# A change to a kernel

A Trainium2 kernel in Tile. Each change is traced through the code before it is run; then its result is given, and at the end why.

## The inputs

From the reference program:

~~~python
kernel_name = 'mk_xattn_ffn_d2_seqx_r4_4ac187'
~~~

The reference program's inputs, by name, type and shape:

~~~text
x: float32 [4, 1024, 256]
ctx_1024: float32 [4, 64, 256]
L0_xattn_conv_w: float32 [4, 256, 256]
L0_xattn_conv_b: float32 [256]
L0_ffn_routing_W: float32 [8, 256]
L0_ffn_expert_bias: float32 [8]
L0_ffn_sW1: float32 [256, 128]
L0_ffn_sb1: float32 [128]
L0_ffn_sW2: float32 [128, 256]
L0_ffn_sb2: float32 [256]
L0_ffn_rW1: float32 [8, 256, 128]
L0_ffn_rb1: float32 [8, 128]
L0_ffn_rW2: float32 [8, 128, 256]
L0_ffn_rb2: float32 [8, 256]
L1_xattn_Wq: float32 [256, 1024]
L1_xattn_bq: float32 [1024]
L1_xattn_Wk: float32 [256, 1024]
L1_xattn_bk: float32 [1024]
L1_xattn_Wv: float32 [256, 1024]
L1_xattn_bv: float32 [1024]
L1_xattn_Wo: float32 [1024, 256]
L1_xattn_bo: float32 [256]
L1_ffn_Wr: float32 [256, 8]
L1_ffn_W1: float32 [8, 256, 384]
L1_ffn_W2: float32 [8, 384, 256]
L1_ffn_W3: float32 [8, 256, 384]
~~~

## The kernel

This version passes the check below. Parts that the changes do not touch are left out, as marked.

~~~python
import math
from contextlib import ExitStack
import concourse.bass as bass
import concourse.tile as tile
from concourse import mybir
from concourse._compat import with_exitstack
from concourse.masks import make_identity
F32 = mybir.dt.float32
I32 = mybir.dt.int32
AF = mybir.ActivationFunctionType
ALU = mybir.AluOpType
AX = mybir.AxisListType
P = 128
B, T, D = 4, 1024, 256
NC = D // P
S = 64
GT = 4
GN = GT * P
E = 8
CONV = 512
RATE = 4
COMP = S // RATE
HEADS, HD = 16, 64
HP = HEADS // 2
HK = HEADS * S
HID = 384
NH = HID // P
EPS = 1e-5
OFF_M, OFF_VO = 0, NC * HK
OFF_W3, OFF_W2, EXPERT = NC * HID, 2 * NC * HID, 2 * NC * HID + NH * D
SLOT = max(OFF_VO + HP * D, 2 * EXPERT)
WHY = "worked out from counts, which cannot leave these bounds"
N = B * T
CAP = N + P
TILES = (2 * N + E * (P - 1)) // P
SPARE = TILES - 2 * N // P
ROWS = E * CAP + SPARE * P
EXTRA = (0, 4)
def interleave(main, side):
    for _ in main:
        next(side, None)
    for _ in side:
        pass
@with_exitstack
def kernel_body(
    ctx: ExitStack,
    tc: tile.TileContext,
    x: bass.AP,
# ... lines 49 to 73 left out
):
    nc = tc.nc
    const = ctx.enter_context(tc.tile_pool(name="const", bufs=1))
    xpool = ctx.enter_context(tc.tile_pool(name="xres", bufs=1))
    bigpool = ctx.enter_context(tc.tile_pool(name="big", bufs=1))
    small = ctx.enter_context(tc.tile_pool(name="small", bufs=2))
    ps_mm = ctx.enter_context(tc.tile_pool(name="ps_mm", bufs=6, space=bass.MemoryType.PSUM))
    ps_o = ctx.enter_context(tc.tile_pool(name="ps_o", bufs=2, space=bass.MemoryType.PSUM))
    route = ctx.enter_context(tc.tile_pool(name="route", bufs=1))
    w0_stack = ctx.enter_context(ExitStack())
    wpool = w0_stack.enter_context(tc.tile_pool(name="w0", bufs=1))
    a_stack = w0_stack.enter_context(ExitStack())
    work0 = a_stack.enter_context(tc.tile_pool(name="work0", bufs=2))
    big = bigpool.tile([P, B * SLOT], F32, tag="big", name="big")
    def att(b, lo, n, parts=slice(None)):
        at = b * SLOT + lo
        return big[parts, at : at + n]
    def spare(b, lo, n):
        return att(b, OFF_VO + lo, n)
    class Scratch:
        def __init__(self, b):
            self.b, self.at = b, 0
        def tile(self, shape, dtype, tag, name):
            dims = dict(zip("abc", shape[1:]))
            ap = spare(self.b, self.at, math.prod(dims.values()))[: shape[0]]
            self.at += math.prod(dims.values())
            return ap.rearrange(f"p ({' '.join(dims)}) -> p {' '.join(dims)}", **dims)
    def mm_tile(name):
        return ps_mm.tile([P, GN], F32, tag="mm", name=name)
    def o_tile(name):
        return ps_o.tile([P, D], F32, tag="o", name=name)
    xres = [[xpool.tile([P, GT, D], F32, tag=f"x{b}{h}", name=f"x_{b}_{h}") for h in range(2)] for b in range(B)]
    rows = x.rearrange("b (h j p) d -> b h p j d", h=2, p=P)
    xs_tiles = {}
    def load_group(b, h):
        xs = work0.tile([P, GT, D], F32, tag="xs", name=f"xs_{b}_{h}", bufs=3)
        lo, end = (COMP, CONV) if h == 0 else (CONV + S, T)
        full = (GT - 1) * P
        nc.sync.dma_start(xs[:, : GT - 1, :], x[b, lo : lo + full, :].rearrange("(j p) d -> p j d", p=P))
        nc.sync.dma_start(xs[: end - lo - full, GT - 1, :], x[b, lo + full : end, :])
        if h == 1:
            nc.sync.dma_start(xs[P - S :, GT - 1, :], mem[b])
        nc.sync.dma_start(xres[b][h], rows[b, h])
        xs_tiles[b, h] = xs
    l0_order = [(b, 1) for b in range(B)] + [(b, 0) for b in range(B)]
    for k in range(3):
        load_group(*l0_order[k])
    w1_0 = wpool.tile([P, E, NC, P], F32, tag="w1_0", name="w1_0")
    w2_0 = wpool.tile([P, E, D], F32, tag="w2_0", name="w2_0")
    b2_0 = wpool.tile([P, E, D], F32, tag="b2_0", name="b2_0")
    sw1 = work0.tile([P, NC, P], F32, tag="sw1", name="sw1", bufs=1)
    sw2 = work0.tile([P, D], F32, tag="sw2", name="sw2", bufs=1)
    sb2_r = work0.tile([1, D], F32, tag="sb2_r", name="sb2_r", bufs=1)
    b1_c = work0.tile([P, E + 1], F32, tag="b1_c", name="b1_c", bufs=1)
    sb1_c = b1_c[:, E:]
    rw_0 = work0.tile([P, NC, E], F32, tag="rw_0", name="rw_0", bufs=1)
    eb_0 = work0.tile([P, E], F32, tag="eb_0", name="eb_0", bufs=1)
# ... lines 131 to 136 left out
    ident = const.tile([P, P], F32, tag="ident", name="ident")
    make_identity(nc, ident)
    neg_half = const.tile([P, GT], F32, tag="neg_half", name="neg_half")
    nc.gpsimd.memset(neg_half, -0.5)
    half_c = const.tile([P, 2 * B * GT * 2], F32, tag="half_c", name="half_c")
    nc.gpsimd.memset(half_c, 0.5)
    before = const.tile([P, E, E], F32, tag="before", name="before")
# ... lines 144 to 146 left out
    wr_1 = const.tile([P, NC, E], F32, tag="wr_1", name="wr_1")
    nc.scalar.dma_start(wr_1, Wr.rearrange("(c p) e -> p c e", p=P))
    bo_bc = const.tile([P, D], F32, tag="bo_bc", name="bo_bc")
    nc.scalar.dma_start(bo_bc, bo.partition_broadcast(P))
    zeros_c = const.tile([P, D // 8], F32, tag="zeros", name="zeros")
    nc.gpsimd.memset(zeros_c, 0.0)
    zeros = zeros_c.unsqueeze(1).to_broadcast([P, 8, D // 8])
    ones = const.tile([P, P], F32, tag="ones", name="ones")
    nc.gpsimd.memset(ones, 1.0)
    tri = const.tile([P, P], F32, tag="tri", name="tri")
# ... lines 157 to 160 left out
    cap_c = const.tile([P, GT, E], F32, tag="cap_c", name="cap_c")
    for e in range(E):
        nc.gpsimd.memset(cap_c[:, :, e : e + 1], float(e * CAP))
    tile_i = const.tile([P, TILES], I32, tag="tile_i", name="tile_i")
    nc.gpsimd.iota(tile_i, [[1, TILES]], base=0, channel_multiplier=0)
    tile_n = const.tile([P, TILES], F32, tag="tile_n", name="tile_n")
    nc.gpsimd.tensor_copy(tile_n, tile_i)
    row_i = const.tile([P, 1], I32, tag="row_i", name="row_i")
    nc.gpsimd.iota(row_i, [[0, 1]], base=0, channel_multiplier=1)
    row_n = const.tile([P, 1], F32, tag="row_n", name="row_n")
    nc.gpsimd.tensor_copy(row_n, row_i)
    token_i = const.tile([P, 2 * B, GT], I32, tag="token_i", name="token_i")
    nc.gpsimd.iota(token_i.rearrange("p g j -> p (g j)"), [[P, 2 * B * GT]], base=0, channel_multiplier=1)
    last_rstd = []
    def ln_begin(src, parts, name):
        stats = small.tile([P, GT, 6], F32, tag="stats", name=f"stats_{name}")
        mv = small.tile([P, GT, 2], F32, tag="mv", name=f"mv_{name}", bufs=4)
        ve = small.tile([P, GT], F32, tag="ve", name=f"ve_{name}", bufs=4)
        rstd = small.tile([P, GT], F32, tag="rstd", name=f"rstd_{name}", bufs=4)
        n = len(parts)
        if min(parts) < P:
            nc.vector.memset(mv, 0.0)
        for j, p in enumerate(parts):
            nc.vector.bn_stats(stats[:p, j, :], src[:p, j, :])
            nc.vector.bn_aggr(mv[:p, j, :], stats[:p, j, :])
        nc.vector.tensor_scalar_add(ve[:, :n], mv[:, :n, 1], EPS)
        last_rstd.append(nc.gpsimd.tensor_tensor(rstd[:, :n], ve[:, :n], neg_half[:, :n], ALU.pow))
        return mv, rstd
    def ln_end(dst, src, parts, name, state, on_act=False):
        mv, rstd = state
        n = len(parts)
        if on_act:
            shift = small.tile([P, GT], F32, tag="shift", name=f"shift_{name}", bufs=4)
            nc.vector.scalar_tensor_tensor(shift[:, :n], mv[:, :n, 0], -1.0, rstd[:, :n], ALU.mult, ALU.mult)
            for j, p in enumerate(parts):
                nc.scalar.activation(
                    dst[:p, j, :], src[:p, j, :], AF.Identity, bias=shift[:p, j : j + 1], scale=rstd[:p, j : j + 1]
                )
            return
        for j, p in enumerate(parts):
            nc.vector.tensor_scalar(
                dst[:p, j, :], src[:p, j, :], mv[:p, j, 0:1], rstd[:p, j : j + 1], ALU.subtract, ALU.mult
            )
    def layernorm(dst, src, parts, name):
        ln_end(dst, src, parts, name, ln_begin(src, parts, name))
    def transposed(xn, name, pool, tag="xnT"):
        xnT = pool.tile([P, NC, GN], F32, tag=tag, name=f"xnT_{name}")
        for c in range(NC):
            tr = mm_tile(f"tr_{name}_{c}")
            for j in range(GT):
                nc.tensor.transpose(tr[:, j * P : (j + 1) * P], xn[:, j, c * P : (c + 1) * P], ident)
            nc.scalar.copy(xnT[:, c, :], tr)
        return xnT
    def gate_logits(xnT, w, name):
        ps = mm_tile(f"gl_{name}")
        for j in range(GT):
            for c in range(NC):
                nc.tensor.matmul(
                    ps[:, j * E : (j + 1) * E],
                    xnT[:, c, j * P : (j + 1) * P],
                    w[:, c, :],
                    start=(c == 0),
                    stop=(c == NC - 1),
                )
        return ps[:, : GT * E].rearrange("p (j e) -> p j e", e=E)
    def top2(a, name, each):
        gt = small.tile([P, GT, E, E], F32, tag="gt", name=f"gt_{name}", bufs=1)
        eq = small.tile([P, GT, E, E], F32, tag="eq", name=f"eq_{name}", bufs=1)
        sel = small.tile([P, GT, E], F32, tag="sel", name=f"sel_{name}")
# ... lines 230 to 239 left out
        return sel
    def unordered(inst, group):
        tc.declare_no_dep(inst.ins, group=group, reason="disjoint rows")
        tc.add_to_no_dep_group(group, inst.ins)
    class Layer:
        def __init__(self, n, offsets, pool):
            self.n, self.pool = n, pool
            self.extra = EXTRA[n]
            self.xsorted = tc.dram_tile([ROWS, D + self.extra], F32, name=f"xsorted{n}")
            if self.extra:
                self.pos = self.keep([P, TILES], "pos")
                self.pads = self.keep([P, self.extra], "pads")
                nc.gpsimd.memset(self.pads, 0.0)
            else:
                self.ysorted = tc.dram_tile([TILES * P, D], F32, name=f"ysorted{n}")
                self.yrow = self.keep([P, 2 * B, GT, 2], "yrow", I32)
            self.choice = self.keep([P, 2 * B, GT, 2, E], "choice")
            self.row_of = self.keep([P, 2 * B, GT, 2], "row_of")
            self.logit = self.keep([P, 2 * B, GT, 2], "logit")
            if n == 0:
                self.weight = self.keep([P, 2 * B, GT, 2], "weight")
            self.first, self.offset = self.keep([1, TILES], "first", I32), self.keep([1, TILES], "offset", I32)
            self.behind = self.keep([1, E], "behind", I32)
            self.taken = [self.keep([P, E], "taken")]
            nc.gpsimd.memset(self.taken[0], 0.0)
            self.last_off = sum(offsets)
            self.off_c = self.keep([1, E], "off_c")
            for e in range(E):
                nc.gpsimd.memset(self.off_c[:, e : e + 1], float((offsets + [0])[e]))
        def zero_spare(self):
            for k in range(SPARE):
                self.zero_rows(E * CAP + k * P)
        def keep(self, shape, name, dtype=F32):
            return self.pool.tile(shape, dtype, tag=f"{name}{self.n}", name=f"{name}{self.n}")
        def zero_rows(self, at):
            rows = self.xsorted[at : at + P, :] if isinstance(at, int) else self.xsorted[bass.ds(at, P), :]
            dma = nc.sync.dma_start(rows[:, :D].rearrange("p (k d) -> p k d", k=8), zeros)
            unordered(dma, f"scatter{self.n}")
            if self.extra:
                unordered(nc.sync.dma_start(rows[:, D:], self.pads), f"scatter{self.n}")
    def route_group(layer, g, lg, xn, name):
        each = layer.choice[:, g]
        sel = top2(lg, name, each)
        yield
        cum = small.tile([P, GT, E], F32, tag="cum", name=f"cum_{name}")
        total = layer.keep([P, E], f"taken_{g}_")
        taken = layer.taken[-1]
        nc.vector.tensor_copy(cum[:, 0, :], taken)
        for j in range(GT):
            nc.vector.tensor_tensor(cum[:, j + 1, :] if j < GT - 1 else total, cum[:, j, :], sel[:, j, :], ALU.add)
        layer.taken.append(total)
        l2 = small.tile([P, GT, 2, E], F32, tag="l2", name=f"l2_{name}", bufs=1)
        nc.vector.tensor_tensor(l2, each, lg.unsqueeze(2).to_broadcast([P, GT, 2, E]), ALU.mult)
        nc.vector.tensor_reduce(layer.logit[:, g], l2, AX.X, ALU.add)
        ps = o_tile(f"rank_{name}")[:, : GT * E]
        nc.tensor.matmul(ps, tri, sel.rearrange("p j e -> p (j e)"), start=True, stop=False)
        nc.tensor.matmul(ps, ones, cum.rearrange("p j e -> p (j e)"), start=False, stop=True)
        yield
        place = small.tile([P, GT, E], F32, tag="place", name=f"place_{name}")
        nc.vector.tensor_tensor(place, ps.rearrange("p (j e) -> p j e", e=E), cap_c, ALU.add)
        mine = small.tile([P, GT, 2, E], F32, tag="mine", name=f"mine_{name}", bufs=1)
        nc.vector.tensor_tensor(mine, each, place.unsqueeze(2).to_broadcast([P, GT, 2, E]), ALU.mult)
        nc.vector.tensor_reduce(layer.row_of[:, g], mine, AX.X, ALU.add)
        slot = small.tile([P, GT, 2], I32, tag="slot", name=f"slot_{name}", bufs=3)
        nc.vector.tensor_copy(slot, layer.row_of[:, g])
        yield
        for j in range(GT):
            with tc.issue_after(last_rstd[-1].ins):
                for k in range(2):
                    dma = nc.gpsimd.indirect_dma_start(
                        out=layer.xsorted,
                        out_offset=bass.IndirectOffsetOnAxis(ap=slot[:, j, k : k + 1], axis=0),
                        in_=xn[:, j, : D + layer.extra],
                        in_offset=None,
                    )
                    unordered(dma, f"scatter{layer.n}")
            yield
    def combine(layer, g, j, pool):
        xg = xres[g // 2][g % 2]
        for k in range(2):
            y = pool.tile([P, D], F32, tag="yk", name=f"yk{layer.n}_{g}{j}{k}", bufs=6)
            with tc.issue_after(last_rstd[-1].ins):
                nc.gpsimd.indirect_dma_start(
                    out=y,
                    out_offset=None,
                    in_=layer.ysorted,
                    in_offset=bass.IndirectOffsetOnAxis(ap=layer.yrow[:, g, j, k : k + 1], axis=0),
                )
            nc.vector.scalar_tensor_tensor(
                xg[:, j, :], y, layer.weight[:, g, j, k : k + 1], xg[:, j, :], ALU.mult, ALU.add
            )
    layer0 = Layer(0, [NC * P] * (E - 1), route)
    def expert_weights():
        lastrow = spare(1, 0, E * P).rearrange("p (e f) -> p e f", e=E)
        nc.sync.dma_start(lastrow, rW1[:, D - 1, :].partition_broadcast(P))
        for c in range(NC):
            nc.sync.dma_start(w1_0[:, :, c, :], rW1[:, c * P : (c + 1) * P, :].rearrange("e p f -> p e f"))
        tr = o_tile("b1r")[:E, :P]
        nc.tensor.transpose(tr, b1_c[:, :E], ident)
        b1r = spare(1, E * P, P)[:E]
        nc.scalar.copy(b1r, tr)
        yield
        nc.sync.dma_start(w2_0, rW2.rearrange("e p d -> p e d"))
        nc.sync.dma_start(b2_0, rb2.partition_broadcast(P))
        with tc.issue_after(last_rstd[-1].ins):
            for c in range(NC):
                nc.gpsimd.tensor_tensor(w1_0[:, :, c, :], w1_0[:, :, c, :], lastrow, ALU.subtract)
            nc.gpsimd.dma_start(w1_0[P - 1 :, :, NC - 1, :], b1r)
    def l0_memory(i):
        b, h = l0_order[i]
        xs = xs_tiles[b, h]
        parts = [P] * (GT - 1) + [P - COMP if h == 0 else P - S]
        state = ln_begin(xs, parts, f"m{i}")
        yield
        ln_end(xs, xs, parts, f"m{i}", state, on_act=True)
    def l0_norm(i):
        b, h = l0_order[i]
        xg, xs = xres[b][h], xs_tiles.pop((b, h))
        nc.vector.tensor_tensor(xg, xg, xs, ALU.add)
        xn = work0.tile([P, GT, D], F32, tag="xn", name=f"xn_a{i}", bufs=3)
        state = ln_begin(xg, [P] * GT, f"a{i}")
        yield
        ln_end(xn, xg, [P] * GT, f"a{i}", state, on_act=True)
        ready[0, i] = (xn, transposed(xn, f"a{i}", work0))
    def l0_logits(i):
        xn, xnT = ready.pop((0, i))
        gl = gate_logits(xnT, rw_0, f"a{i}")
        nc.gpsimd.memset(xn[:, :, D - 1 :], 1.0)
        ps = mm_tile(f"h_a{i}")
        for c in range(NC):
            nc.tensor.matmul(ps, sw1[:, c, :], xnT[:, c, :], start=(c == 0), stop=(c == NC - 1))
        sig = work0.tile([P, GN], F32, tag="sig", name=f"sig_a{i}")
        nc.scalar.activation(sig, ps, AF.Sigmoid, bias=sb1_c)
        ready[0, i] = (xn, gl, ps, sig)
    def l0_route(i):
        b, h = l0_order[i]
        xn, gl, ps, sig = ready.pop((0, i))
        lg = small.tile([P, GT, E], F32, tag="lg", name=f"lg_a{i}")
        nc.vector.tensor_tensor(lg, gl, eb_0.unsqueeze(1).to_broadcast([P, GT, E]), ALU.add)
        hT = work0.tile([P, GN], F32, tag="hT", name=f"hT_a{i}")
        nc.vector.scalar_tensor_tensor(hT, ps, sb1_c, sig, ALU.add, ALU.mult)
        ready[0, i] = hT
        yield
        yield from route_group(layer0, 2 * b + h, lg, xn, f"a{i}")
    def l0_shared(i):
        b, h = l0_order[i]
        xg, hT = xres[b][h], ready.pop((0, i))
# ... lines 387 to 395 left out
        for po, both in sums:
            yield
            nc.vector.tensor_tensor(both, po, both, ALU.add)
    def l0_weights():
        n = 2 * B * GT * 2
        lg = layer0.logit.rearrange("p g j k -> p (g j k)")
        w = layer0.weight.rearrange("p g j k -> p (g j k)")
        na, g, s, z, q = (small.tile([P, n], F32, tag=t, name=f"{t}_w", bufs=1) for t in ("na", "g", "s", "z", "q"))
        nc.vector.scalar_tensor_tensor(na, lg, -1.0, lg, ALU.mult, ALU.min)
        nc.scalar.activation(g, na, AF.Sigmoid)
        nc.vector.tensor_scalar(s, g, -1.0, 2.0, ALU.mult, ALU.add)
        nc.vector.reciprocal(s, s)
        nc.vector.tensor_tensor(s, s, g, ALU.mult)
        nc.vector.tensor_tensor(z, s, s, ALU.mult)
        nc.vector.tensor_scalar(q, z, 1.0 / 17.0, None, ALU.mult)
        for k in range(15, 1, -2):
            nc.vector.scalar_tensor_tensor(q, q, 1.0 / k, z, ALU.add, ALU.mult)
        nc.vector.scalar_tensor_tensor(q, q, 1.0, s, ALU.add, ALU.mult)
        nc.vector.tensor_scalar(na, lg, 0.0, None, ALU.max)
        nc.vector.scalar_tensor_tensor(q, q, 2.0, na, ALU.mult, ALU.add)
        nc.gpsimd.tensor_tensor(w, q, half_c, ALU.pow)
    def load_values(tab, i, n, top, engines):
        _, vals = nc.values_load_multi_w_load_instructions(
            tab[:, i : i + n], engines=engines, min_val=0, max_val=top, skip_runtime_bounds_check_because=WHY
        )
        return {i + k: v for k, v in enumerate(vals)}
    PE, DVE, SP = mybir.EngineType.PE, mybir.EngineType.DVE, mybir.EngineType.SP
    def l0_tiles(pool, table):
        first, offset = table
        step = 8
        rows, offs = {}, {}
        w1 = w1_0.rearrange("p e c f -> p (e c f)")
        w2 = w2_0.rearrange("p e d -> p (e d)")
        b2 = b2_0.rearrange("p e d -> p (e d)")
        pairs = [range(i, min(i + 2, TILES)) for i in range(0, TILES, 2)]
        def fetch(q):
            i = pairs[q][0]
            if i % step == 0:
                n = min(step, TILES - i)
                rows.update(load_values(first, i, n, ROWS - P, [SP]))
                offs.update(load_values(offset, i, n, layer0.last_off, [PE, DVE]))
            xt = pool.tile([P, 2, D], F32, tag="xt", name=f"xt0_{q}", bufs=5)
            for k, i in enumerate(pairs[q]):
                nc.sync.dma_start(xt[:, k, :], layer0.xsorted[bass.ds(rows[i], P), :])
            return xt
        def turn(q, xt):
            n = len(pairs[q])
            tr = mm_tile(f"xtr0_{q}")
            for k in range(n):
                for c in range(NC):
                    at = (k * NC + c) * P
                    nc.tensor.transpose(tr[:, at : at + P], xt[:, k, c * P : (c + 1) * P], ident)
            xT = pool.tile([P, 2, NC, P], F32, tag="xT", name=f"xT0_{q}", bufs=3)
            nc.scalar.copy(xT[:, :n].rearrange("p k c t -> p (k c t)"), tr[:, : n * D])
            return xT
        def up(q, xT):
            n = len(pairs[q])
            ps = o_tile(f"h0_{q}")[:, : n * P]
            for k, i in enumerate(pairs[q]):
                for c in range(NC):
                    w = w1[:, bass.ds(offs[i] + c * P, P)]
# ... lines 457 to 459 left out
            sig = pool.tile([P, 2 * P], F32, tag="usig", name=f"usig0_{q}")
            u = pool.tile([P, 2 * P], F32, tag="u", name=f"u0_{q}")
# ... lines 462 to 464 left out
        def down(q, u):
            n = len(pairs[q])
            tr = o_tile(f"utr0_{q}")[:, : n * P]
            for k in range(n):
                nc.tensor.transpose(tr[:, k * P : (k + 1) * P], u[:, k * P : (k + 1) * P], ident)
            uT = pool.tile([P, 2 * P], F32, tag="uT", name=f"uT0_{q}")
            nc.scalar.copy(uT[:, : n * P], tr)
            return uT
        def out_(q, uT):
            n = len(pairs[q])
            po = mm_tile(f"yo0_{q}")
            y = pool.tile([P, 2, D], F32, tag="y", name=f"y0_{q}", bufs=3)
            for k, i in enumerate(pairs[q]):
                nc.tensor.matmul(
                    po[:, k * D : (k + 1) * D],
                    uT[:, k * P : (k + 1) * P],
                    w2[:, bass.ds(offs[i], D)],
                    start=True,
                    stop=True,
                )
            for k, i in enumerate(pairs[q]):
                nc.vector.tensor_tensor(y[:, k, :], po[:, k * D : (k + 1) * D], b2[:, bass.ds(offs[i], D)], ALU.add)
            at = pairs[q][0] * P
            dst = layer0.ysorted[at : at + n * P, :].rearrange("(k p) d -> p k d", p=P)
            nc.sync.dma_start(dst, y[:, :n, :])
        ahead, last = 4, len(pairs)
        xts = {q: fetch(q) for q in range(ahead)}
        xTs = {q: turn(q, xts.pop(q)) for q in range(2)}
        uTs = {}
        for q in range(last + 1):
            if q + ahead < last:
                xts[q + ahead] = fetch(q + ahead)
            if q < last:
                u = up(q, xTs.pop(q))
            if q > 0:
                out_(q - 1, uTs.pop(q - 1))
            if q + 2 < last:
                xTs[q + 2] = turn(q + 2, xts.pop(q + 2))
            if q < last:
                uTs[q] = down(q, u)
    def project(ctxT, w, bT, dst, name):
        for pr in range(HP):
            ps = mm_tile(f"{name}_{pr}")[:, :D]
            for c in range(NC):
                nc.tensor.matmul(
                    ps, w[:, c, pr * P : (pr + 1) * P], ctxT[:, c, :], start=(c == 0), stop=(c == NC - 1)
                )
            nc.scalar.activation(dst[:, pr, :], ps, AF.Identity, bias=bT[:, pr : pr + 1])
            yield
    def setup_keys(pool, ctxT, wk, wq, biases):
        kT = pool.tile([P, HP, B * S], F32, tag="kvT", name="kT")
        yield from project(ctxT, wk, biases[:, 1, :], kT, "k")
        last = pool.tile([P, HP, 1], F32, tag="last", name="last")
# ... lines 518 to 539 left out
    def setup_values(pool, ctxT, wv, wo, biases):
        vT = pool.tile([P, HP, B * S], F32, tag="kvT", name="vT")
# ... lines 542 to 564 left out
    def at_prep(pool, b, h):
        name = f"b{b}{h}"
        xg = xres[b][h]
        xn = pool.tile([P, GT, D], F32, tag="xn", name=f"xn_{name}")
        layernorm(xn, xg, [P] * GT, name)
        nc.vector.memset(xn[:, :, D - 1 :], 1.0)
        yield
        ready[1, b, h] = transposed(xn, name, pool)
    def at_scores(pool, b, h, j):
        name = f"{b}{h}{j}"
        xnT = ready[1, b, h]
        L = pool.tile([P, HEADS, S], F32, tag="L", name=f"L_{name}", bufs=5)
        mx = small.tile([P, HEADS], F32, tag="mx", name=f"mx_{name}", bufs=4)
        sm = small.tile([P, HEADS], F32, tag="sm", name=f"sm_{name}", bufs=4)
        for half in range(2):
# ... lines 580 to 602 left out
    def at_normalise(L, sm):
        nc.vector.reciprocal(sm, sm)
        nc.vector.tensor_tensor(L, L, sm.unsqueeze(2).to_broadcast([P, HEADS, S]), ALU.mult)
    def at_turn(pool, b, h, j, L):
        name = f"{b}{h}{j}"
        pT = pool.tile([P, HP, P], F32, tag="pT", name=f"pT_{name}")
        for half in range(2):
            tr = mm_tile(f"pt_{name}_{half}")
            for k in range(GT):
                pr = half * GT + k
                nc.tensor.transpose(tr[:, k * P : (k + 1) * P], L[:, 2 * pr : 2 * pr + 2, :], ident)
            nc.scalar.copy(pT[:, half * GT : (half + 1) * GT, :], tr.rearrange("p (k t) -> p k t", k=GT))
        return pT
    def at_out(b, h, j, pT):
        xg = xres[b][h]
        po = o_tile(f"ao_{b}{h}{j}")
        for pr in range(HP):
            nc.tensor.matmul(
                po,
                pT[:, pr, :],
                att(b, OFF_VO + pr * D, D),
                start=(pr == 0),
                stop=(pr == HP - 1),
            )
        nc.vector.tensor_tensor(xg[:, j, :], po, xg[:, j, :], ALU.add)
    def load_experts(n):
        for i in range(2):
            e = 2 * n + i
            def part(lo, k, f):
                at = n * SLOT + i * EXPERT + lo
                return big[:, at : at + k * f].rearrange("p (c f) -> p c f", f=f)
            nc.sync.dma_start(part(0, NC, HID), W1[e].rearrange("(c p) f -> p c f", p=P))
            nc.sync.dma_start(part(OFF_W3, NC, HID), W3[e].rearrange("(c p) f -> p c f", p=P))
            nc.sync.dma_start(part(OFF_W2, NH, D), W2[e].rearrange("(k p) d -> p k d", p=P))
    def l1_route(pool, b, h):
        name = f"c{b}{h}"
        xg = xres[b][h]
        g = 2 * b + h
        xn = pool.tile([P, GT, D + layer1.extra], F32, tag="xnr", name=f"xnr_{name}")
        layernorm(xn[:, :, :D], xg, [P] * GT, name)
        nc.sync.dma_start(acc[g * GN : (g + 1) * GN, :].rearrange("(j p) d -> p j d", p=P), xg)
        yield
        xnT = transposed(xn, name, pool, "xnrT")
        yield
        lg = small.tile([P, GT, E], F32, tag="lg", name=f"lg_{name}")
        nc.vector.tensor_copy(lg, gate_logits(xnT, wr_1, name))
        yield
        scatter = route_group(layer1, g, lg, xn, name)
        for _ in range(3):
            next(scatter)
        ex, lk = xn[:, :, D:], layer1.logit[:, g]
        w = small.tile([P, GT, 2], F32, tag="w", name=f"w_{name}")
        nc.vector.tensor_copy(ex[:, :, 0].bitcast(I32), token_i[:, g])
        nc.vector.tensor_copy(ex[:, :, 1], layer1.row_of[:, g, :, 0])
        nc.vector.tensor_tensor(w[:, :, 1], lk[:, :, 1], lk[:, :, 0], ALU.subtract)
        nc.scalar.activation(w[:, :, 1], w[:, :, 1], AF.Exp)
        nc.vector.tensor_scalar(w[:, :, 0], w[:, :, 1], 1.0, None, ALU.add)
        nc.vector.reciprocal(w[:, :, 0], w[:, :, 0])
        nc.vector.tensor_tensor(ex[:, :, 2], w[:, :, 1], w[:, :, 0], ALU.mult)
        nc.vector.tensor_tensor(ex[:, :, 3], w[:, :, 0], ex[:, :, 2], ALU.subtract)
        yield from scatter
    def tile_table(layer, pool):
        ps = o_tile("counts")[:, :E]
        nc.tensor.matmul(ps, ones, layer.taken[-1], start=True, stop=True)
        count = pool.tile([P, E], F32, tag="count", name="count")
        nc.vector.tensor_copy(count, ps)
        behind_f = pool.tile([1, E], F32, tag="behind_f", name="behind_f")
        behind = layer.behind
        nc.vector.tensor_tensor(behind_f, count[:1], cap_c[:1, 0, :], ALU.add)
        nc.vector.tensor_copy(behind, behind_f)
        for v in load_values(behind, 0, E, E * CAP - P, [SP]).values():
            layer.zero_rows(v)
        tiles_of = pool.tile([P, E], F32, tag="tiles_of", name="tiles_of")
        more = pool.tile([P, E, N // P], F32, tag="more", name="more")
# ... lines 677 to 681 left out
        begins = pool.tile([P, E], F32, tag="begins", name="begins")
        parts = P if layer.extra else 1
        ends = pool.tile([parts, E], F32, tag="ends", name="ends")
        upto = pool.tile([P, E, E], F32, tag="upto", name="upto")
# ... lines 686 to 688 left out
        past = pool.tile([parts, TILES, E], F32, tag="past", name="past")
# ... lines 690 to 695 left out
        skip = pool.tile([parts, E], F32, tag="skip", name="skip")
        nc.vector.tensor_scalar(skip, tiles_of[:parts], -float(P), float(CAP), ALU.mult, ALU.add)
        prod = pool.tile([parts, TILES, E], F32, tag="prod", name="prod")
        tab = pool.tile([parts, TILES], F32, tag="tab", name="tab")
# ... lines 700 to 704 left out
        off = pool.tile([1, TILES], F32, tag="off", name="off")
# ... lines 706 to 715 left out
        shift = pool.tile([P, E], F32, tag="shift", name="shift")
        nc.vector.scalar_tensor_tensor(shift, begins, float(P), cap_c[:, 0, :], ALU.mult, ALU.subtract)
        k = 2 * B * GT * 2
        moved = pool.tile([P, k, E], F32, tag="moved", name="moved")
        at = pool.tile([P, k], F32, tag="at", name="at")
        nc.vector.tensor_tensor(
            moved,
            layer.choice.rearrange("p g j k e -> p (g j k) e"),
            shift.unsqueeze(1).to_broadcast([P, k, E]),
            ALU.mult,
        )
        nc.vector.tensor_reduce(at, moved, AX.X, ALU.add)
        nc.vector.tensor_tensor(
            layer.yrow.rearrange("p g j k -> p (g j k)"), at, layer.row_of.rearrange("p g j k -> p (g j k)"), ALU.add
        )
    def l1_tiles(pool, table):
        first, offset = table
        step = 8
        rows, offs, exs = {}, {}, {}
        def fetch(i):
            if i % step == 0:
                n = min(step, TILES - i)
                rows.update(load_values(first, i, n, ROWS - P, [SP]))
                offs.update(load_values(offset, i, n, layer1.last_off, [PE]))
            xt = pool.tile([P, D + layer1.extra], F32, tag="xt", name=f"xt_{i}", bufs=8)
            nc.sync.dma_start(xt, layer1.xsorted[bass.ds(rows[i], P), :])
            return xt
        def turn(i, xt):
            exs[i] = xt[:, D:]
            tr = mm_tile(f"xtr_{i}")[:, :D]
            for c in range(NC):
                nc.tensor.transpose(tr[:, c * P : (c + 1) * P], xt[:, c * P : (c + 1) * P], ident)
            xT = pool.tile([P, NC, P], F32, tag="xT", name=f"xT_{i}")
            nc.scalar.copy(xT.rearrange("p c t -> p (c t)"), tr)
            return xT
        def up(i, xT):
            ps_h, ps_g = mm_tile(f"h_{i}")[:, :HID], mm_tile(f"g_{i}")[:, :HID]
            for ps, lo in ((ps_h, 0), (ps_g, OFF_W3)):
                for c in range(NC):
                    w = big[:, bass.ds(offs[i] + lo + c * HID, HID)]
                    nc.tensor.matmul(ps, xT[:, c, :], w, start=(c == 0), stop=(c == NC - 1))
            sig = pool.tile([P, HID], F32, tag="usig", name=f"usig_{i}")
            u = pool.tile([P, HID], F32, tag="u", name=f"u_{i}")
            nc.scalar.activation(sig, ps_h, AF.Sigmoid)
            nc.vector.tensor_tensor(u, ps_h, sig, ALU.mult)
            nc.vector.tensor_tensor(u, u, ps_g, ALU.mult)
            return u
        def down(i, u):
            tr = mm_tile(f"utr_{i}")[:, :HID]
            for k in range(NH):
                nc.tensor.transpose(tr[:, k * P : (k + 1) * P], u[:, k * P : (k + 1) * P], ident)
            uT = pool.tile([P, NH, P], F32, tag="uT", name=f"uT_{i}")
            nc.scalar.copy(uT.rearrange("p k t -> p (k t)"), tr)
            return uT
        def out_(i, uT):
            po = o_tile(f"yo_{i}")
            ex = exs.pop(i)
            wt = small.tile([P, 2], F32, tag="wt", name=f"wt_{i}", bufs=3)
            nc.vector.scalar_tensor_tensor(
                wt[:, :1], ex[:, 1:2], layer1.pos[:, i : i + 1], ex[:, 3:4], ALU.is_equal, ALU.mult
            )
            nc.vector.tensor_tensor(wt[:, 1:], wt[:, :1], ex[:, 2:3], ALU.add)
            for k in range(NH):
                w = big[:, bass.ds(offs[i] + OFF_W2 + k * D, D)]
                nc.tensor.matmul(po, uT[:, k, :], w, start=(k == 0), stop=(k == NH - 1))
            y = pool.tile([P, D], F32, tag="y", name=f"y_{i}", bufs=4)
            nc.vector.tensor_scalar(y, po, wt[:, 1:], None, ALU.mult)
            nc.gpsimd.indirect_dma_start(
                out=acc,
                out_offset=bass.IndirectOffsetOnAxis(ap=ex[:, :1].bitcast(I32), axis=0),
                in_=y,
                in_offset=None,
                compute_op=ALU.add,
            )
        ahead = 3
        xts = {i: fetch(i) for i in range(ahead)}
        xTs = {0: turn(0, xts.pop(0))}
        us, uTs = {}, {}
        for i in range(TILES + 1):
            if i + ahead < TILES:
                xts[i + ahead] = fetch(i + ahead)
            if i < TILES:
                us[i] = up(i, xTs.pop(i))
            if i > 0:
                out_(i - 1, uTs.pop(i - 1))
            if i + 1 < TILES:
                xTs[i + 1] = turn(i + 1, xts.pop(i + 1))
# ... lines 803 to 805 left out
    order = [(b, h) for b in range(B) for h in range(2)]
    setup_stack = ctx.enter_context(ExitStack())
    sp = setup_stack.enter_context(tc.tile_pool(name="setup", bufs=1, side="right"))
    def kv_weight(w, name):
        t = spare(B - 1, 0, NC * HK).rearrange("p (c f) -> p c f", c=NC)
        nc.sync.dma_start(t, w.rearrange("(c p) f -> p c f", p=P))
        return t
    def qo_weight(w, name):
        t = sp.tile([P, HP, D], F32, tag="wqo", name=name)
        nc.sync.dma_start(t, w.rearrange("(g p) d -> p g d", p=P))
        return t
    def setup():
        biases = sp.tile([P, 3, HP], F32, tag="biases", name="biases")
        for i, bT in enumerate((bqT, bkT, bvT)):
            nc.sync.dma_start(biases[:, i, :], bT)
        cn = sp.tile([P, 2, D], F32, tag="kvT", name="cn")
# ... lines 822 to 824 left out
        ctxT = sp.tile([P, NC, B * S], F32, tag="ctxT", name="ctxT")
# ... lines 826 to 853 left out
        po = o_tile("comp_ps")
# ... lines 855 to 865 left out
    def step(gen):
        return next(gen, None)
    def fill(n):
        for _ in range(n):
            if not held:
                held.extend(k for k in [next(also)] if k)
    conv, experts = compress(), expert_weights()
    groups = len(l0_order)
    with tc.manual_schedule(engines={mybir.EngineType.DVE, mybir.EngineType.PE}):
# ... lines 875 to 878 left out
        for i in range(groups):
# ... lines 880 to 911 left out
            if i > 0:
                for _ in behind:
                    pass
            behind = route_i
        for _ in behind:
            pass
        while not held:
            fill(1)
    a_stack.close()
    with tc.tile_pool(name="tiles0", bufs=2) as lp:
        table = tile_table(layer0, Scratch(0))
        ends = next(table)
        for _ in table:
            pass
        l0_tiles(lp, ends)
        for _ in also:
            pass
        l0_weights()
    w0_stack.close()
    setup_stack.close()
    route1 = ctx.enter_context(tc.tile_pool(name="route1", bufs=1))
    layer1 = Layer(1, [EXPERT + (SLOT - 2 * EXPERT if e % 2 else 0) for e in range(E - 1)], route1)
    acc = tc.dram_tile([N + P, D], F32, name="acc")
    nc.gpsimd.iota(layer1.pads[:, :1].bitcast(I32), [[0, 1]], base=N, channel_multiplier=1)
    nc.gpsimd.memset(layer1.pads[:, 1:2], -1.0)
    layer1.zero_spare()
    tp = ctx.enter_context(tc.tile_pool(name="table", bufs=1, side="right"))
    with tc.tile_pool(name="att", bufs=2) as ap:
        tiles = [(b, h, j) for b, h in order for j in range(GT)]
        groups = len(order)
        lag = 2
        def feed(g):
            b, h = order[g]
            for half in range(2):
                for j in range(2):
                    combine(layer0, 2 * b + h, 2 * half + j, ap)
                yield
            yield from at_prep(ap, b, h)
        feeds = [feed(g) for g in range(groups)]
        routes = [l1_route(ap, b, h) for b, h in order]
        def go(gens, g):
            if 0 <= g < groups:
                next(gens[g], None)
        with tc.manual_schedule(engines={mybir.EngineType.PE, mybir.EngineType.Activation}):
            for _ in feeds[0]:
                pass
            go(feeds, 1)
            pending = []
# ... lines 960 to 991 left out
            for g in range(groups):
                for _ in routes[g]:
                    pass
    with tc.tile_pool(name="l1", bufs=2) as lp:
        l1_tiles(lp, next(tile_table(layer1, tp)))
    rows = out.rearrange("b t d -> (b t) d")
    for g in range(2 * B):
        at = slice(g * GN, (g + 1) * GN)
        nc.sync.dma_start(rows[at], acc[at, :])
def kernel(**inputs):
    import numpy as _np
    import concourse.bacc as _bacc
    from concourse.bass_utils import run_bass_kernel_spmd as _run
    a = {k: _np.asarray(v) for k, v in inputs.items()}
    def columns(v):
        return v.reshape(-1, P).T
    laid = {
        "x": a["x"],
        "mem": a["ctx_1024"],
        "conv_w": a["L0_xattn_conv_w"],
        "conv_b": a["L0_xattn_conv_b"],
        "routing_wT": a["L0_ffn_routing_W"].T,
        "expert_bias": a["L0_ffn_expert_bias"],
        "sW1": a["L0_ffn_sW1"],
        "sW2": a["L0_ffn_sW2"],
        "rW1": a["L0_ffn_rW1"],
        "rW2": a["L0_ffn_rW2"],
        "b1T": _np.concatenate([a["L0_ffn_rb1"], a["L0_ffn_sb1"][None]]).T,
        "sb2": a["L0_ffn_sb2"],
        "rb2": a["L0_ffn_rb2"],
        "WqT": a["L1_xattn_Wq"].T,
        "bqT": columns(a["L1_xattn_bq"]),
        "Wk": a["L1_xattn_Wk"],
        "bkT": columns(a["L1_xattn_bk"]),
        "Wv": a["L1_xattn_Wv"],
        "bvT": columns(a["L1_xattn_bv"]),
        "Wo": a["L1_xattn_Wo"],
        "bo": a["L1_xattn_bo"],
        "Wr": a["L1_ffn_Wr"],
        "W1": a["L1_ffn_W1"],
        "W2": a["L1_ffn_W2"],
        "W3": a["L1_ffn_W3"],
    }
    nc = _bacc.Bacc("TRN2", target_bir_lowering=False, num_devices=1)
    arrays, args = {}, []
    for name, v in laid.items():
        v = _np.ascontiguousarray(v)
        arrays[f"in_{name}_dram"] = v
        args.append(
            nc.dram_tensor(f"in_{name}_dram", v.shape, mybir.dt.from_np(v.dtype), kind="ExternalInput").ap()
        )
    args.append(nc.dram_tensor("out_0_dram", (B, T, D), F32, kind="ExternalOutput").ap())
    with tile.TileContext(nc) as tc:
        kernel_body(tc, *args)
    r = _run(nc, [arrays], core_ids=[0])
    return r.results[0]["out_0_dram"]
~~~

## The check

Each version is built for the chip and then run in the instruction-level simulator with its race detector on. The run must end, and the outputs must be finite and agree with the reference within bounds. A version can fail by a data race, a semaphore race, a deadlock, NaN or inf, wrong values, a read of memory that it has not written, or a refusal by the build. The simulator fills memory that was never written with NaN and refuses most reads of bytes that still belong to an earlier tile. Tile gives a tile its slot at its first write; tiles of one tag take their slots in the order in which the code first writes them, while other ready work may be reordered; a deadlock over slots is found when the kernel is built.

## Change 1, to the kernel above

~~~diff
--- before.py
+++ after.py
@@ -35,7 +35,7 @@
 TILES = (2 * N + E * (P - 1)) // P
 SPARE = TILES - 2 * N // P
 ROWS = E * CAP + SPARE * P
-EXTRA = (0, 4)
+EXTRA = (2, 0)
 def interleave(main, side):
     for _ in main:
         next(side, None)
@@ -104,6 +104,7 @@
         return ps_o.tile([P, D], F32, tag="o", name=name)
     xres = [[xpool.tile([P, GT, D], F32, tag=f"x{b}{h}", name=f"x_{b}_{h}") for h in range(2)] for b in range(B)]
     rows = x.rearrange("b (h j p) d -> b h p j d", h=2, p=P)
+    orows = out.rearrange("b (h j p) d -> b h p j d", h=2, p=P)
     xs_tiles = {}
     def load_group(b, h):
         xs = work0.tile([P, GT, D], F32, tag="xs", name=f"xs_{b}_{h}", bufs=3)
@@ -171,6 +172,8 @@
     nc.gpsimd.tensor_copy(row_n, row_i)
     token_i = const.tile([P, 2 * B, GT], I32, tag="token_i", name="token_i")
     nc.gpsimd.iota(token_i.rearrange("p g j -> p (g j)"), [[P, 2 * B * GT]], base=0, channel_multiplier=1)
+    token_2 = const.tile([P, 2 * B, GT], F32, tag="token_2", name="token_2")
+    nc.gpsimd.tensor_scalar(token_2, token_i, 2.0, None, ALU.mult)
     last_rstd = []
     def ln_begin(src, parts, name):
         stats = small.tile([P, GT, 6], F32, tag="stats", name=f"stats_{name}")
@@ -256,8 +259,7 @@
             self.choice = self.keep([P, 2 * B, GT, 2, E], "choice")
             self.row_of = self.keep([P, 2 * B, GT, 2], "row_of")
             self.logit = self.keep([P, 2 * B, GT, 2], "logit")
-            if n == 0:
-                self.weight = self.keep([P, 2 * B, GT, 2], "weight")
+            self.weight = self.keep([P, 2 * B, GT, 2], "weight")
             self.first, self.offset = self.keep([1, TILES], "first", I32), self.keep([1, TILES], "offset", I32)
             self.behind = self.keep([1, E], "behind", I32)
             self.taken = [self.keep([P, E], "taken")]
@@ -302,6 +304,8 @@
         nc.vector.tensor_reduce(layer.row_of[:, g], mine, AX.X, ALU.add)
         slot = small.tile([P, GT, 2], I32, tag="slot", name=f"slot_{name}", bufs=3)
         nc.vector.tensor_copy(slot, layer.row_of[:, g])
+        if layer is layer0:
+            nc.vector.tensor_copy(xn[:, :, D + 1], layer.row_of[:, g, :, 0])
         yield
         for j in range(GT):
             with tc.issue_after(last_rstd[-1].ins):
@@ -314,21 +318,33 @@
                     )
                     unordered(dma, f"scatter{layer.n}")
             yield
-    def combine(layer, g, j, pool):
+    def combine(g, j, pool):
+        xg = xres[g // 2][g % 2]
+        y = pool.tile([P, 2, D], F32, tag="yk", name=f"yk_{g}{j}", bufs=6)
+        at = 2 * (g * GN + j * P)
+        nc.sync.dma_start(y, ytok[at : at + 2 * P, :].rearrange("(p k) d -> p k d", k=2))
+        for k in range(2):
+            nc.vector.scalar_tensor_tensor(
+                xg[:, j, :], y[:, k, :], layer0.weight[:, g, j, k : k + 1], xg[:, j, :], ALU.mult, ALU.add
+            )
+    def combine1(g, j, pool):
         xg = xres[g // 2][g % 2]
         for k in range(2):
-            y = pool.tile([P, D], F32, tag="yk", name=f"yk{layer.n}_{g}{j}{k}", bufs=6)
+            y = pool.tile([P, D], F32, tag="yk", name=f"yk1_{g}{j}{k}", bufs=6)
             with tc.issue_after(last_rstd[-1].ins):
                 nc.gpsimd.indirect_dma_start(
                     out=y,
                     out_offset=None,
-                    in_=layer.ysorted,
-                    in_offset=bass.IndirectOffsetOnAxis(ap=layer.yrow[:, g, j, k : k + 1], axis=0),
+                    in_=layer1.ysorted,
+                    in_offset=bass.IndirectOffsetOnAxis(ap=layer1.yrow[:, g, j, k : k + 1], axis=0),
                 )
             nc.vector.scalar_tensor_tensor(
-                xg[:, j, :], y, layer.weight[:, g, j, k : k + 1], xg[:, j, :], ALU.mult, ALU.add
+                xg[:, j, :], y, layer1.weight[:, g, j, k : k + 1], xg[:, j, :], ALU.mult, ALU.add
             )
     layer0 = Layer(0, [NC * P] * (E - 1), route)
+    nc.gpsimd.tensor_scalar(layer0.pads[:, :1], row_n, 2.0, float(2 * N), ALU.mult, ALU.add)
+    nc.gpsimd.memset(layer0.pads[:, 1:], -1.0)
+    ytok = tc.dram_tile([2 * (N + P), D], F32, name="ytok")
     def expert_weights():
         lastrow = spare(1, 0, E * P).rearrange("p (e f) -> p e f", e=E)
         nc.sync.dma_start(lastrow, rW1[:, D - 1, :].partition_broadcast(P))
@@ -356,15 +372,17 @@
         b, h = l0_order[i]
         xg, xs = xres[b][h], xs_tiles.pop((b, h))
         nc.vector.tensor_tensor(xg, xg, xs, ALU.add)
-        xn = work0.tile([P, GT, D], F32, tag="xn", name=f"xn_a{i}", bufs=3)
+        xn = work0.tile([P, GT, D + layer0.extra], F32, tag="xn", name=f"xn_a{i}", bufs=3)
         state = ln_begin(xg, [P] * GT, f"a{i}")
         yield
-        ln_end(xn, xg, [P] * GT, f"a{i}", state, on_act=True)
+        ln_end(xn[:, :, :D], xg, [P] * GT, f"a{i}", state, on_act=True)
         ready[0, i] = (xn, transposed(xn, f"a{i}", work0))
     def l0_logits(i):
         xn, xnT = ready.pop((0, i))
         gl = gate_logits(xnT, rw_0, f"a{i}")
-        nc.gpsimd.memset(xn[:, :, D - 1 :], 1.0)
+        b, h = l0_order[i]
+        nc.gpsimd.memset(xn[:, :, D - 1 : D], 1.0)
+        nc.gpsimd.tensor_copy(xn[:, :, D], token_2[:, 2 * b + h])
         ps = mm_tile(f"h_a{i}")
         for c in range(NC):
             nc.tensor.matmul(ps, sw1[:, c, :], xnT[:, c, :], start=(c == 0), stop=(c == NC - 1))
@@ -434,12 +452,17 @@
                 n = min(step, TILES - i)
                 rows.update(load_values(first, i, n, ROWS - P, [SP]))
                 offs.update(load_values(offset, i, n, layer0.last_off, [PE, DVE]))
-            xt = pool.tile([P, 2, D], F32, tag="xt", name=f"xt0_{q}", bufs=5)
+            xt = pool.tile([P, 2, D + layer0.extra], F32, tag="xt", name=f"xt0_{q}", bufs=7)
             for k, i in enumerate(pairs[q]):
                 nc.sync.dma_start(xt[:, k, :], layer0.xsorted[bass.ds(rows[i], P), :])
             return xt
         def turn(q, xt):
             n = len(pairs[q])
+            i = pairs[q][0]
+            to = small.tile([P, 2], F32, tag="to", name=f"to_{q}", bufs=2)
+            dest[q] = small.tile([P, 2], I32, tag="dest", name=f"dest_{q}", bufs=4)
+            nc.vector.tensor_tensor(to[:, :n], xt[:, :n, D + 1], layer0.pos[:, i : i + n], ALU.not_equal)
+            nc.vector.tensor_tensor(dest[q][:, :n], to[:, :n], xt[:, :n, D], ALU.add)
             tr = mm_tile(f"xtr0_{q}")
             for k in range(n):
                 for c in range(NC):
@@ -473,7 +496,7 @@
         def out_(q, uT):
             n = len(pairs[q])
             po = mm_tile(f"yo0_{q}")
-            y = pool.tile([P, 2, D], F32, tag="y", name=f"y0_{q}", bufs=3)
+            y = pool.tile([P, 2, D], F32, tag="y", name=f"y0_{q}", bufs=6)
             for k, i in enumerate(pairs[q]):
                 nc.tensor.matmul(
                     po[:, k * D : (k + 1) * D],
@@ -484,9 +507,15 @@
                 )
             for k, i in enumerate(pairs[q]):
                 nc.vector.tensor_tensor(y[:, k, :], po[:, k * D : (k + 1) * D], b2[:, bass.ds(offs[i], D)], ALU.add)
-            at = pairs[q][0] * P
-            dst = layer0.ysorted[at : at + n * P, :].rearrange("(k p) d -> p k d", p=P)
-            nc.sync.dma_start(dst, y[:, :n, :])
+            for k in range(n):
+                dma = nc.gpsimd.indirect_dma_start(
+                    out=ytok,
+                    out_offset=bass.IndirectOffsetOnAxis(ap=dest[q][:, k : k + 1], axis=0),
+                    in_=y[:, k, :],
+                    in_offset=None,
+                )
+                unordered(dma, "ytok")
+        dest = {}
         ahead, last = 4, len(pairs)
         xts = {q: fetch(q) for q in range(ahead)}
         xTs = {q: turn(q, xts.pop(q)) for q in range(2)}
@@ -638,9 +667,8 @@
         name = f"c{b}{h}"
         xg = xres[b][h]
         g = 2 * b + h
-        xn = pool.tile([P, GT, D + layer1.extra], F32, tag="xnr", name=f"xnr_{name}")
-        layernorm(xn[:, :, :D], xg, [P] * GT, name)
-        nc.sync.dma_start(acc[g * GN : (g + 1) * GN, :].rearrange("(j p) d -> p j d", p=P), xg)
+        xn = pool.tile([P, GT, D], F32, tag="xnr", name=f"xnr_{name}")
+        layernorm(xn, xg, [P] * GT, name)
         yield
         xnT = transposed(xn, name, pool, "xnrT")
         yield
@@ -650,16 +678,12 @@
         scatter = route_group(layer1, g, lg, xn, name)
         for _ in range(3):
             next(scatter)
-        ex, lk = xn[:, :, D:], layer1.logit[:, g]
-        w = small.tile([P, GT, 2], F32, tag="w", name=f"w_{name}")
-        nc.vector.tensor_copy(ex[:, :, 0].bitcast(I32), token_i[:, g])
-        nc.vector.tensor_copy(ex[:, :, 1], layer1.row_of[:, g, :, 0])
+        w, lk = layer1.weight[:, g], layer1.logit[:, g]
         nc.vector.tensor_tensor(w[:, :, 1], lk[:, :, 1], lk[:, :, 0], ALU.subtract)
         nc.scalar.activation(w[:, :, 1], w[:, :, 1], AF.Exp)
         nc.vector.tensor_scalar(w[:, :, 0], w[:, :, 1], 1.0, None, ALU.add)
         nc.vector.reciprocal(w[:, :, 0], w[:, :, 0])
-        nc.vector.tensor_tensor(ex[:, :, 2], w[:, :, 1], w[:, :, 0], ALU.mult)
-        nc.vector.tensor_tensor(ex[:, :, 3], w[:, :, 0], ex[:, :, 2], ALU.subtract)
+        nc.vector.tensor_tensor(w[:, :, 1], w[:, :, 1], w[:, :, 0], ALU.mult)
         yield from scatter
     def tile_table(layer, pool):
         ps = o_tile("counts")[:, :E]
@@ -731,17 +755,16 @@
     def l1_tiles(pool, table):
         first, offset = table
         step = 8
-        rows, offs, exs = {}, {}, {}
+        rows, offs = {}, {}
         def fetch(i):
             if i % step == 0:
                 n = min(step, TILES - i)
                 rows.update(load_values(first, i, n, ROWS - P, [SP]))
                 offs.update(load_values(offset, i, n, layer1.last_off, [PE]))
-            xt = pool.tile([P, D + layer1.extra], F32, tag="xt", name=f"xt_{i}", bufs=8)
+            xt = pool.tile([P, D], F32, tag="xt", name=f"xt_{i}", bufs=4)
             nc.sync.dma_start(xt, layer1.xsorted[bass.ds(rows[i], P), :])
             return xt
         def turn(i, xt):
-            exs[i] = xt[:, D:]
             tr = mm_tile(f"xtr_{i}")[:, :D]
             for c in range(NC):
                 nc.tensor.transpose(tr[:, c * P : (c + 1) * P], xt[:, c * P : (c + 1) * P], ident)
@@ -769,24 +792,12 @@
             return uT
         def out_(i, uT):
             po = o_tile(f"yo_{i}")
-            ex = exs.pop(i)
-            wt = small.tile([P, 2], F32, tag="wt", name=f"wt_{i}", bufs=3)
-            nc.vector.scalar_tensor_tensor(
-                wt[:, :1], ex[:, 1:2], layer1.pos[:, i : i + 1], ex[:, 3:4], ALU.is_equal, ALU.mult
-            )
-            nc.vector.tensor_tensor(wt[:, 1:], wt[:, :1], ex[:, 2:3], ALU.add)
             for k in range(NH):
                 w = big[:, bass.ds(offs[i] + OFF_W2 + k * D, D)]
                 nc.tensor.matmul(po, uT[:, k, :], w, start=(k == 0), stop=(k == NH - 1))
-            y = pool.tile([P, D], F32, tag="y", name=f"y_{i}", bufs=4)
-            nc.vector.tensor_scalar(y, po, wt[:, 1:], None, ALU.mult)
-            nc.gpsimd.indirect_dma_start(
-                out=acc,
-                out_offset=bass.IndirectOffsetOnAxis(ap=ex[:, :1].bitcast(I32), axis=0),
-                in_=y,
-                in_offset=None,
-                compute_op=ALU.add,
-            )
+            y = pool.tile([P, D], F32, tag="y", name=f"y_{i}", bufs=3)
+            nc.vector.tensor_copy(y, po)
+            nc.sync.dma_start(layer1.ysorted[i * P : (i + 1) * P, :], y)
         ahead = 3
         xts = {i: fetch(i) for i in range(ahead)}
         xTs = {0: turn(0, xts.pop(0))}
@@ -920,10 +931,7 @@
     a_stack.close()
     with tc.tile_pool(name="tiles0", bufs=2) as lp:
         table = tile_table(layer0, Scratch(0))
-        ends = next(table)
-        for _ in table:
-            pass
-        l0_tiles(lp, ends)
+        l0_tiles(lp, next(table))
         for _ in also:
             pass
         l0_weights()
@@ -931,11 +939,7 @@
     setup_stack.close()
     route1 = ctx.enter_context(tc.tile_pool(name="route1", bufs=1))
     layer1 = Layer(1, [EXPERT + (SLOT - 2 * EXPERT if e % 2 else 0) for e in range(E - 1)], route1)
-    acc = tc.dram_tile([N + P, D], F32, name="acc")
-    nc.gpsimd.iota(layer1.pads[:, :1].bitcast(I32), [[0, 1]], base=N, channel_multiplier=1)
-    nc.gpsimd.memset(layer1.pads[:, 1:2], -1.0)
     layer1.zero_spare()
-    tp = ctx.enter_context(tc.tile_pool(name="table", bufs=1, side="right"))
     with tc.tile_pool(name="att", bufs=2) as ap:
         tiles = [(b, h, j) for b, h in order for j in range(GT)]
         groups = len(order)
@@ -944,7 +948,7 @@
             b, h = order[g]
             for half in range(2):
                 for j in range(2):
-                    combine(layer0, 2 * b + h, 2 * half + j, ap)
+                    combine(2 * b + h, 2 * half + j, ap)
                 yield
             yield from at_prep(ap, b, h)
         feeds = [feed(g) for g in range(groups)]
@@ -992,12 +996,16 @@
             for g in range(groups):
                 for _ in routes[g]:
                     pass
-    with tc.tile_pool(name="l1", bufs=2) as lp:
-        l1_tiles(lp, next(tile_table(layer1, tp)))
-    rows = out.rearrange("b t d -> (b t) d")
-    for g in range(2 * B):
-        at = slice(g * GN, (g + 1) * GN)
-        nc.sync.dma_start(rows[at], acc[at, :])
+    with tc.tile_pool(name="table", bufs=1) as tp, tc.tile_pool(name="l1", bufs=2) as lp:
+        table = tile_table(layer1, tp)
+        ends = next(table)
+        for _ in table:
+            pass
+        l1_tiles(lp, ends)
+        for b, h in order:
+            for j in range(GT):
+                combine1(2 * b + h, j, lp)
+            nc.sync.dma_start(orows[b, h], xres[b][h])
 def kernel(**inputs):
     import numpy as _np
     import concourse.bacc as _bacc
~~~

### Trace

1. The hunks, in order.
 - `EXTRA = (2, 0)`: layer 0 rows become 258 floats wide, layer 1 rows 256.
 - `orows`: a view of `out`. `token_2`: a const tile, [P, 8, 4] F32, written on gpsimd.
 - `Layer.weight` now exists for both layers. `pos` and `pads` move to layer 0, `ysorted` and `yrow` to layer 1.
 - `route_group`: writes `xn[:, :, D + 1]` for layer 0.
 - `combine`: a plain load from `ytok`. `combine1`: gathers from `layer1.ysorted`.
 - Layer 0 pads are written, and `ytok` [2*(N+P), D] is created in DRAM.
 - `l0_norm`/`l0_logits`: wider `xn`, with column D filled.
 - `l0_tiles`: `xt` gets bufs=7 and `y` bufs=6, new tags `to` (2) and `dest` (4), and the output becomes an indirect scatter under `unordered(dma, "ytok")`.
 - `l1_route`, `l1_tiles`: the extra columns and `acc` are gone, and `y` is stored by SP.
 - The drivers: tables, pools and the final output loop.

2. Constants. N=4096, CAP=4224, TILES=(8192+1016)//128=71, SPARE=7, ROWS=33792+896=34688. There are 36 pairs, and the last has n=1. Every index used is far below 2^24, so fp32 holds it exactly.

3. Who writes the 258 columns of `xn` before the scatter? `ln_end(xn[:, :, :D], ...)` fills 0..255. The memset `D - 1 : D` sets column 255. `tensor_copy(xn[:, :, D], token_2[:, 2 * b + h])` fills 256. The copy of `row_of[:, g, :, 0]` fills 257 before the yield that precedes the scatter. `transposed` reads only the first 256 columns. The DMA slice is `: D + layer.extra`=258 and matches the row of `xsorted`. The bytes are all written.

4. Are the pads written before use? `row_n` precedes `layer0`, and `pads` column 0 becomes 2p+8192 and column 1 becomes -1 directly after construction. `zero_rows` sends both parts. The gpsimd operands are SBUF only, so no PSUM rule is broken.

5. The destination arithmetic. The token number is 128*(4g+j)+p. A k=0 row holds its own position in column 257, so `not_equal` against `layer0.pos` gives 0 and the target is 2t. The k=1 row gives 2t+1. `combine` reads from `2 * (g * GN + j * P)` with `(p k) d`, which are rows 2t and 2t+1, and multiplies by the k-th weight. All 8192 real rows are written exactly once. A pad gives 8192+2p+1, at most 8447, inside the 8448 rows. Values and bounds hold, with `pos` meaning first row plus partition; its defining line is left out.

6. Slots for `dest` and `xt`. At trip q, `out_(q-1)` comes before `turn(q+2)`. For q=0, destinations 0 and 1 exist and 2 is created; at q=2, `turn(4)` reuses slot 0, whose scatters were issued at q=1. Four slots suffice. `fetch(q+4)` precedes `turn(q+2)`, so few `xt` tiles are live against 7 slots. The last pair slices `:n` = 1 everywhere. No cycle forms.

7. Scratch for layer 0: spare width is SLOT-OFF_VO=4608-2048=2560 floats. The printed tiles sum to 8+8+8+256+8+8+64+568+8+568+71+71=1646. The later shift/moved/at part is no longer run. Going from 1 to 128 partitions does not change the width. `tile_table` is partly left out; unseen scratch is not guessed.

8. Space. The tiles0 pool needs `xt` 7*2080=14560 (2064 padded to 32 bytes), `xT` 6144, `usig`/`u`/`uT` 6144 and `y` 12288, in all 39136 bytes. It replaces `work0`, closed by `a_stack.close()`, whose `xs` 12288, `xn` 12384, `xnT` 8192, `sig` and `hT` 8192 and weights of over 3000 exceed 44000 with the same outer pools open. So tiles0 is not the peak. In the attention phase `yk` grows by 6144, while the right-side table pool leaves; its `past` and `prod` alone were 4544, with `more` 1024, `upto` 256 and small ones. Growth there is small.

9. Layer 1. `w[:, :, 0]`=1/(1+e) and `w[:, :, 1]`=e/(1+e) land in `layer1.weight` before `combine1`. `ysorted` row i*P is stored for all 71 tiles. `for _ in table` runs the `yrow` part, whose choice and `row_of` are kept tiles. `combine1` reads through tracked tiles, and `orows[b, h]` gets `xres` after both adds. The removal of `acc` takes its preload and final copy with it, and no printed reader remains. `xt` has bufs=4 with ahead=3, which fits. PSUM `po` is read by VectorE only.

10. Are the `ytok` scatters really disjoint, as `unordered(dma, "ytok")` with reason "disjoint rows" claims? Within one DMA, yes: real targets are unique, and pads inside one tile come from consecutive rows with distinct p. Across DMAs, real rows stay distinct. Pad rows do not. `zero_rows(v)` starts at each expert's end, so an expert's partial last tile begins its pads at p'=0 and targets row 8193. Two partial experts both write row 8193.

11. The spare tiles collide more heavily. If x tiles remain unused of the 71, each reads a fully padded block written by `zero_spare`, and each scatters to all 128 odd rows 8193..8447. With roughly half a padding tile per expert, about 68 tiles are used, so 68, 69 and 70 are all pads: 68 and 69 are the k=0 and k=1 scatters of pair 34, and 70 is pair 35. The padding total is fixed: 71*128-8192=896 pad rows share 128 targets, so collisions exist for any routing.

12. Does anything else order them? `y` has 6 slots, so pair q waits for pair q-6 only; the two scatters of pair 34 read one `y` tile and only read it, so no wait arises there. `dest` has 4 slots, which orders pairs four apart. Both go out on the gpsimd queue, but the Trainium skill's DMA page says two DMAs through one engine or queue are not ordered in their writes, and only a completion semaphore orders them. The no-dep group drops exactly that edge.

13. Does it hurt values? Rows from 8192 on are never read by `combine`, whose last row is 8191. The numbers stay right; what remains is a pair of unordered writes to the same DRAM bytes. Compare the scatter group on `xsorted`: real rows, the blocks behind each count, and spare blocks are truly disjoint there, so that precedent does not cover overlapping writes. The former `acc` scatters were not in any no-dep group.

14. Weighing. Values, bounds, slots and space close on printed lines. The one fault found is the write-write overlap in the pad rows of `ytok`, present for every routing and most plainly between neighbouring all-pad tiles. The doubt is whether the detector compares real scatter rows or accepts the declared group. The forecast is a data race on `ytok`, with a pass as the main alternative.

Verdict before the run: it fails with a data race (chance of passing: 43 in 100).

### Result

The version failed with a data race.

~~~text
RaceCondition: Single-core race (core 0)
WRITE(ytok_197) without proper synchronization with prior op WRITE(ytok_197) that updates DMASW3_49 to 288, but this WRITE only waited on DMASW3_49 >= 272. Both are SDMA packets (numbered per (queue, engine) ring, over the whole run, in the order their producers registered them): prior is packet #139 on SWDGE queue 0 (qPoolDynamic) engine 2; current is packet #140 on SWDGE queue 0 (qPoolDynamic) engine 0: different SDMA engines of one queue, and nothing but a waited semaphore orders packets across engines. Remedy: wait the earlier DMA's semaphore before issuing the later one, or keep every pac [cut]
Prior Instruction I-3379 :  PL DMACopy wait:S[DVE_49]>=590 out=[dt.float32@ytok_197_set:[[256, 8448], [1, 256]]] in=[dt.float32@y0_34_3372_set:[[512, 128], [1, 256]], dt.int32@dest_34_3288_set:[[2, 128], [1, 1]], R[Pool_last_index_3377]] queue=qPoolDynamic mode=Copy oob_is_err=True cce_op=AluOpType.bypass single_packet=False ant_dge_precooked=False  update:S[DMASW3_49]+=16
Current Instruction I-3382 :  PL DMACopy wait:S[DVE_49]>=591 out=[dt.float32@ytok_197_set:[[256, 8448], [1, 256]]] in=[dt.float32@y0_34_3372_set+256:[[512, 128], [1, 256]], dt.int32@dest_34_3288_set+1:[[2, 128], [1, 1]], R[Pool_last_index_3380]] queue=qPoolDynamic mode=Copy oob_is_err=True cce_op=AluOpType.bypass single_packet=False ant_dge_precooked=False  update:S[DMASW4_49]+=16
~~~

## Trying a fix

Steps 10 to 12 found it: I-3379 and I-3382 scatter `y0_34` through `dest_34`; the second waited only for DMASW3_49 >= 272, not 288. The `ytok` group claims disjointness that pad rows lack, so ordering can be restored by dropping that declaration.

~~~diff
--- before.py
+++ after.py
@@ -515,5 +515,4 @@
                     in_offset=None,
                 )
-                unordered(dma, "ytok")
         dest = {}
         ahead, last = 4, len(pairs)
~~~

Without the group, Tile sees two writes of `ytok` and makes each scatter wait for the completion of the one before, as it did for `acc`. That covers the partial tiles and the spare tiles alike. No slot, byte or value changes, and the waits point backwards in queue order, so no cycle is likely. The remaining risk is a later fault in the layer 1 half, hidden so far. Chance of passing: 87 in 100.

The patched version passed the check.

The run confirms that the declaration was the fault's lever: with it gone, the detector and the value checks pass (not run on a chip). The patch cures the race but adds more order than needed. It makes scatters of real rows wait too, so the overlap between `ytok` scatters is given up. Another place to mend is the pad targets: a larger `ytok` with pad rows distinct per tile would make the group's claim true.

## Why change 1 failed

The deciding rule is in the message and in the Trainium skill's DMA page: one engine or queue does not order the writes of two DMAs, and a waited completion semaphore does. It follows that a no-dependency group is sound only where every pair of its writes, pads included, is disjoint or is ordered by some other wait, as the `dest` slots order pairs four apart. Before the change, the stores to `ysorted` went to separate rows per pair, and the scatters to `acc`, whose pads also shared targets, were in no such group.

On a chip the overlap should do no harm: by the code, `combine` reads only rows up to 8191, so whichever pad write lands is never used (not run).

The trace in hindsight. The forecast was right. Steps 10 to 12 decided it. Recounted and holding: 71 tiles, 896 pads on 128 targets, last target 8447, 1646 of 2560 scratch floats for the printed tiles, 39136 bytes. "About 68 tiles are used" in step 11 was an estimate, which the named pair fits. Steps 5, 7 and 9 lean on left-out lines of `tile_table`. The doubt in step 14, whether the detector "accepts the declared group", is settled: it does not, where the writes overlap and no other wait orders them. The pass of the patched version bears out that no second fault in layer 1 was hidden behind this one.

To carry over. When a scatter is put in a no-dependency group as disjoint, work out the targets of the padding rows across all DMAs of the group as well as those of the real rows, even if nothing reads the dump rows.
